# A change to a kernel

A Trainium2 kernel in raw Bass. Each change is traced through the code before it is run; then its result is given, and at the end why.

## The inputs

From the reference program:

~~~python
kernel_name = 'mk_recurrent_d2_jaxref_r8_3ac51d'
~~~

The reference program's inputs, by name, type and shape:

~~~text
L0_attn_x: float32 [8, 512, 128]
L0_attn_W: float32 [128, 384]
L0_attn_b: float32 [384]
L0_ffn_ln_g: float32 [128]
L0_ffn_ln_b: float32 [128]
L0_ffn_aw1: float32 [128, 512]
L0_ffn_ab1: float32 [512]
L0_ffn_aw2: float32 [512, 128]
L0_ffn_ab2: float32 [128]
L0_ffn_gate_w: float32 [128, 6]
L0_ffn_gate_b: float32 [6]
L0_ffn_ew1: float32 [6, 128, 256]
L0_ffn_eb1: float32 [6, 256]
L0_ffn_ew2: float32 [6, 256, 128]
L0_ffn_eb2: float32 [6, 128]
L0_ffn_gens: float32 [4, 128, 128]
L0_ffn_gc_w: float32 [256, 1]
L0_ffn_gc_b: float32 [1]
L1_attn_Mq: float32 [128, 512]
L1_attn_Mk: float32 [128, 512]
L1_attn_Mv: float32 [128, 128]
L1_ffn_Wg: float32 [128, 8]
L1_ffn_bg: float32 [8]
L1_ffn_W1: float32 [8, 128, 512]
L1_ffn_b1: float32 [8, 512]
L1_ffn_W2: float32 [8, 512, 128]
L1_ffn_b2: float32 [8, 128]
~~~

## The kernel

This version passes the check below. Parts that the changes do not touch are left out, as marked.

~~~python
from contextlib import ExitStack
import concourse.bass as bass
from concourse import mybir
F32 = mybir.dt.float32
F32R = mybir.dt.float32r
ALU = mybir.AluOpType
ACT = mybir.ActivationFunctionType
AX = mybir.AxisListType
P = 128
EPS = 1e-5
BIG = 3.0e38
TAYLOR = 12
SQUARE = 4
def recurrent_d2_kernel(nc, x, W, b, ln_g, ln_b, aw1, ab1, aw2, ab2, gate_w, gate_b, ew1, eb1, ew2, eb2,
                        gens, gc_w, gc_b, Mq, Mk, Mv, Wg, bg, W1, b1, W2, b2, out):
    B, T, D = x.shape
    TT = T // P
    NT = B * TT
    AC = aw1.shape[1] // P
    E0, H0 = ew1.shape[0], ew1.shape[2]
    EC = H0 // P
    E1, H1 = W1.shape[0], W1.shape[2]
    HC = H1 // P
    G = gens.shape[0]
    HEADS = 8
    KS = Mq.shape[1] // HEADS
    HT = T // HEADS
    VD = D // HEADS
    SC0 = float(D) ** -0.5
    SC1 = float(KS) ** -0.5
# ... lines 31 to 35 left out
    with ExitStack() as ctx:
        def sb(name, shape, dt=F32):
            return ctx.enter_context(nc.sbuf_tensor(name, shape, dt))
        early = ctx.enter_context(ExitStack())
        def sbe(name, shape, dt=F32):
            return early.enter_context(nc.sbuf_tensor(name, shape, dt))
        def sem(name):
            return ctx.enter_context(nc.semaphore(name))
        x_all = sb("x_all", [P, NT, D])
        ident = sb("ident", [P, P])
        cols = sb("cols", [P, ROWS])
        mq_d = sb("mq_d", [P, HEADS, 2, KS])
        mk_d = sb("mk_d", [P, HEADS, 2, KS])
        mv = sb("mv", [P, D])
# ... lines 50 to 52 left out
        xn_all = sb("xn_all", [P, NT, D])
        xn2T = sb("xn2T", [P, B * T])
# ... lines 55 to 65 stand in the diff
        w_qkv = sbe("w_qkv", [P, 3 * D])
        bv_bc = sbe("bv_bc", [P, D])
# ... lines 68 to 86 left out
        bn = sbe("bn", [P, NT, 6])
# ... lines 88 to 91 left out
        psum = [ctx.enter_context(nc.psum_tensor(f"bank{i}", [P, T], F32)) for i in range(8)]
        ld_x = [sem(f"ld_x{i}") for i in range(B)]
        ld_w = sem("ld_w")
        ld_late = sem("ld_late")
# ... lines 96 to 99 left out
        N_LD, N_LATE = 16 * 20, 16 * 10
# ... lines 101 to 111 left out
        def _(sp):
# ... lines 113 to 147 left out
        def _(pool):
# ... lines 149 to 156 left out
            pool.affine_select(out=ident[:, :], in_=ident[:, :], compare_op=ALU.not_equal, fill=1.0,
                               base=0, pattern=[[-1, P]], channel_multiplier=1).then_inc(cst, 1)
            pool.affine_select(out=cmask[:, :], in_=cmask[:, :], compare_op=ALU.is_ge, fill=-9.0e15,
                               base=0, pattern=[[-1, P]], channel_multiplier=1).then_inc(cst, 1)
# ... lines 161 to 175 left out
        def _(pe):
# ... lines 177 to 216 left out
        def _(dve):
# ... lines 218 to 300 left out
        def _(pool):
# ... lines 302 to 312 left out
        def _(pe):
# ... lines 314 to 371 left out
        def _(act):
# ... lines 373 to 376 left out
            with act.Fori(0, LOOPS) as i:
                for par in range(2):
# ... lines 379 to 387 left out
                    for t in range(TT):
# ... lines 389 to 391 left out
                        act.activation(pr[t % 2][:, 0:(t + 1) * P], psum[4 + t % 2][:, 0:(t + 1) * P], ACT.Exp,
                                       bias=nm0[:, t % 2:t % 2 + 1], scale=1.0,
                                       accum_out=z0[:, t % 2:t % 2 + 1]).then_inc(a_p, 1)
        @blk.vector
        def _(dve):
# ... lines 397 to 404 left out
            with dve.Fori(0, LOOPS) as i:
                for par in range(2):
# ... lines 407 to 415 left out
                    dve.tensor_scalar(xn2T[:, bass.ds(bt * T, T)], psum[1][:, :], col(ROW_G), col(ROW_LB),
                                      ALU.mult, ALU.add).then_inc(a_x2T, 1)
                    dve.wait_ge(a_qkv, bt * 3 + 3)
                    dve.tensor_tensor(va[par][:, :, :], psum[2][:, :].rearrange("p (t d) -> p t d", t=TT),
                                      bv_bc[:, :].unsqueeze(1).broadcast_to([P, TT, D]), ALU.add).then_inc(a_v, 1)
                    def top(t):
                        s = psum[4 + t % 2]
                        dve.wait_ge(a_s, bt * TT + t + 1)
                        dve.tensor_tensor(s[:, t * P:(t + 1) * P], s[:, t * P:(t + 1) * P], cmask[:, :],
                                          ALU.add).then_inc(a_dm, 1)
# ... lines 426 to 429 left out
                    def store_turned(t):
# ... lines 431 to 433 left out
                        dve.reciprocal(rz0[:, t % 2:t % 2 + 1], z0[:, t % 2:t % 2 + 1]).then_inc(a_rz, 1)
                    def store_values(t):
                        dve.wait_ge(a_rz, bt * TT + t + 3)
                        dve.wait_ge(a_o, bt * TT + t + 3)
                        dve.tensor_scalar(s_all[:, bass.ds(bt * TT + t, 1), :].rearrange("p a d -> p (a d)"),
                                          psum[VBANK[t % 2]][:, 0:P], rz0[:, t % 2:t % 2 + 1], None,
                                          ALU.mult).then_inc(a_os, 1)
# ... lines 441 to 453 left out
        def _(sp):
            sp.sem_inc(a_keep, 2)
            sp.sem_inc(a_o, 2)
# ... lines 457 to 459 left out
        hid = [sbe(f"hid{i}", [P, T]) for i in range(NU)]
        lg = sbe("lg", [P, TT, E1])
        lg0, oh1, oh2, tie, wf = (sbe(n, [P, TT, E0]) for n in ("lg0", "oh1", "oh2", "tie", "wf"))
# ... lines 463 to 468 stand in the diff
        f_dm = sem("f_dm")
        f_th = sem("f_th")
# ... lines 471 to 491 left out
        f_lg3 = sem("f_lg3")
        f_lgs3 = sem("f_lgs3")
        f_s3 = sem("f_s3")
# ... lines 495 to 497 left out
        mm3, mt3, ve3, r3 = (sbe(n, [P, TT]) for n in ("mm3", "mt3", "ve3", "r3"))
        bn3 = sbe("bn3", [P, TT, 6])
# ... lines 500 to 505 stand in the diff
                pool.wait_ge(f_xs3, bt + 1)
                pool.tensor_copy(xn_all[:, bass.ds(bt * TT, TT), :], xs3[:, :, :]).then_inc(f_k3, 1)
        @blk.tensor
        def _(pe):
            pe.wait_ge(a_os, B * TT + 2)
            pe.wait_ge(a_x2T, B + 1)
            pe.wait_ge(ld_late, N_LATE)
            def next_T(bt):
                pe.wait_ge(f_xs3, bt + 1)
                pe.wait_ge(f_ba, bt + 2)
                for t in range(TT):
                    mm = pe.transpose(psum[7][:, t * P:(t + 1) * P], xs3[:, t, :], ident[:, :])
                mm.then_inc(f_T3, 1)
            def next_scores(bt):
                pe.wait_ge(f_Ts3, bt + 1)
                pe.matmul(psum[7][0:E1, :], wg[:, :], xn2T[:, bass.ds(bt * T, T)], start=True, stop=True)\
                  .then_inc(f_lg3, 1)
            def next_turn(bt):
                pe.wait_ge(f_lgs3, bt + 1)
                for t in range(TT):
                    mm = pe.transpose(psum[7][:, t * P:(t + 1) * P], lgT3[:, t * P:(t + 1) * P], ident[:, :])
                mm.then_inc(f_lg3, 1)
            def batch_products(bt, follow):
# ... lines 529 to 534 left out
                def down(n):
                    pe.wait_ge(f_h, bt * CH + n + 1 + NU)
                    if n < AC:
                        dst, w, first, last = psum[4], w_a2[:, n, :], n == 0, n == AC - 1
                        if first:
                            pe.wait_ge(f_ab, bt + 1)
                    else:
                        e, c = (n - AC) // EC, (n - AC) % EC
                        dst, w, first, last = psum[5 + e % 2], w_e2[:, n - AC, :], c == 0, c == EC - 1
# ... lines 544 to 550 left out
                pe.wait_ge(f_s3, bt + 1)
# ... lines 552 to 584 left out
        def _(act):
# ... lines 586 to 596 left out
            def chunks(bt, follow):
                for n in range(CH):
                    act.wait_ge(f_up, bt * CH + n + 1)
                    act.wait_ge(f_dn, bt * CH + n + 1)
                    act.activation(hid[n % NU][:, :], psum[n % NU][:, :], ACT.Gelu,
                                   bias=col((ROW_AB1 if n < AC else ROW_EB1 - AC) + n), scale=1.0).then_inc(f_h, 1)
# ... lines 603 to 618 left out
        def _(dve):
# ... lines 620 to 644 left out
            def finish(bt, step):
# ... lines 646 to 654 left out
                for t in range(TT):
                    ins = dve.bn_stats(bn3[:, t, :], xt(t))
                step(ins)
                dve.memset(ve3[:, TT // 2:TT], EPS)
                for t in range(TT):
                    ins = dve.bn_aggr(mv3[:, t, :], bn3[:, t, :])
                step(ins)
                dve.tensor_tensor(ve3[:, :], ve3[:, :], mv3[:, :, 1], ALU.add).then_inc(f_v3, 1)
            def next_norm(bt):
# ... lines 664 to 667 left out
                for t in range(TT):
                    ins = dve.tensor_scalar(xs3[:, t, :], xt(t), mv3[:, t, 0:1], r3[:, t:t + 1],
# ... lines 670 to 686 left out
            def batch_steps(bt, base, follow):
# ... lines 688 to 716 left out
                def take_expert(e):
# ... lines 718 to 720 left out
                    for t in range(TT):
                        y = psum[5 + e % 2][:, t * P:(t + 1) * P]
                        if e:
                            ins = dve.scalar_tensor_tensor(acc[:, t, :], y, wf[:, t, e:e + 1], acc[:, t, :],
                                                           ALU.mult, ALU.add)
                        else:
                            ins = dve.tensor_scalar(acc[:, t, :], y, wf[:, t, 0:1], None, ALU.mult)
# ... lines 728 to 730 left out
                dve.tensor_tensor(abel[:, :, :], psum[4][:, :].rearrange("p (t d) -> p t d", t=TT),
                                  ab2_bc[:, :].unsqueeze(1).broadcast_to([P, TT, D]), ALU.add).then_inc(f_ab, 1)
# ... lines 733 to 735 left out
                dve.tensor_tensor(acc[:, :, :], acc[:, :, :], psum[7][:, :].rearrange("p (t d) -> p t d", t=TT),
                                  ALU.add).then_inc(f_ba, 1)
# ... lines 738 to 752 left out
                step(dve.tensor_tensor(tb[:, :, :], acc[:, :, :], abel[:, :, :], ALU.subtract))
                dve.tensor_reduce(gz[:, :], ta[:, :, :], AX.X, ALU.add).then_inc(f_gz, 1)
# ... lines 755 to 757 left out
            with dve.Fori(1, B) as bt:
                assert batch_steps(bt, bt * per + (first - per), True) == per
            step, _ = chain(first + (B - 1) * per)
# ... lines 761 to 766 left out
        NB = -(-(NT + E1 - 1) // 3) * 3
        BB = NB // 3
        x_sorted = nc.dram_tensor("x_sorted", [NB * P, D], F32).ap()
        y_sorted = nc.dram_tensor("y_sorted", [NB * P, D], F32).ap()
        b1_bc = sb("b1_bc", [P, E1, H1])
        b2_bc = sb("b2_bc", [P, E1, D])
        zero = sb("zero", [P, D])
        tri = sb("tri", [P, P])
# ... lines 775 to 789 stand in the diff
        t_cst = sem("t_cst")
        t_z = sem("t_z")
        t_mm = sem("t_mm")
        t_c = sem("t_c")
# ... lines 794 to 813 stand in the diff
        xg = [row(0), row(1)]
        xgT = row(2)
        ys = [row(3), row(4)]
        hs, hT = row(5, HC), row(5 + HC, HC)
        yg, th3, ob = (part(5 + 2 * HC + i * TT, TT) for i in range(3))
        slot_b = sb("slot_b", [P, TT], mybir.dt.uint32)
# ... lines 820 to 825 stand in the diff
        n_s = sem("n_s")
        n_mx = sem("n_mx")
        n_e = sem("n_e")
# ... lines 829 to 834 stand in the diff
        m_Ts = sem("m_Ts")
        m_up = sem("m_up")
        m_hs = sem("m_hs")
        m_hT = sem("m_hT")
        m_h = sem("m_h")
# ... lines 840 to 843 left out
        g_y = sem("g_y")
        g_th = sem("g_th")
# ... lines 846 to 867 stand in the diff
            turns.setdefault(AT[j] - 2, []).append((j, XT))
            turns.setdefault(AT[j], []).append((j, UP))
            turns.setdefault((AT + [TURNS - 2])[j + 1] + 1, []).append((j, DN))
            turns.setdefault(AT[j] + 2, []).append((j, HTR))
# ... lines 872 to 882 stand in the diff
            pool.wait_ge(f_dn, B * CH + NU)
            pool.wait_ge(f_s3, B + 2)
            pool.memset(zero[:, :], 0.0).then_inc(t_z, 1)
            pool.memset(ones[:, :], 1.0).then_inc(t_cst, 1)
            pool.memset(reset[:, :, :], 1.0).then_inc(t_cst, 1)
            pool.iota(thr[:, :], pattern=[[P, NT]], base=0, channel_multiplier=0,
                      allow_small_or_imprecise_dtypes=True).then_inc(t_cst, 1)
            pool.iota(blk_no[:, :], pattern=[[1, NB]], base=0, channel_multiplier=0,
                      allow_small_or_imprecise_dtypes=True).then_inc(t_cst, 1)
            pool.wait_ge(t_cst, 4)
# ... lines 893 to 902 stand in the diff
                    pool.wait_ge(n_av, bt * ST + n + 1)
                    pool.tensor_tensor(vs[n % PB][:, :], vt[:, n % TT, :, :].rearrange("p j d -> p (j d)"),
                                       rz[:, n % PB:n % PB + 1].broadcast_to([P, D]), ALU.mult).then_inc(n_vs, 1)
                    if kind == NONE:
                        if n == 0:
                            pool.wait_ge(t_slot, 1)
                            pool.wait_ge(t_z, 1 + 16)
                        pool.indirect_dma_start(
                            out=x_sorted, out_offset=bass.IndirectOffsetOnAxis(ap=slot[:, n:n + 1], axis=0),
                            in_=xn_all[:, n, :], in_offset=None).then_inc(t_sc, 16)
                    if kind == SUMS and n in (0, ST // 2):
                        k = (bt - 4) * 2 + n // (ST // 2)
                        if n == 0:
                            for par in range(2):
                                pool.wait_ge(m_st[par], 16 * 3 * uses(par)[1] + 16)
                        pool.wait_ge(g_o, k + 1)
                        pool.tensor_copy(slot_b[:, :], slot[:, bass.ds(k * TT, TT)]).then_inc(g_sl, 1)
                    if kind == SUMS and n in (1, ST // 2 + 1):
                        for t in range(TT):
                            pool.indirect_dma_start(
                                out=yg[:, t, :], out_offset=None, in_=y_sorted,
                                in_offset=bass.IndirectOffsetOnAxis(ap=slot_b[:, t:t + 1], axis=0)).then_inc(g_y, 16)
            layer1(pool, body)
        @blk.tensor
        def _(pe):
            pe.wait_ge(t_cst, 6)
# ... lines 929 to 972 stand in the diff
                        n, per = uses(j)
                        pe.wait_ge(m_ld[j % 2], 16 * (n + 1) + 16 * per * (bt - 1))
                        pe.wait_ge(m_y, k + (2 if j == 0 else 1))
                        pe.transpose(psum[6][:, 0:P], xg[j % 2][:, :], ident[:, :]).then_inc(m_T, 1)
# ... lines 977 to 990 stand in the diff
                        pe.wait_ge(m_h, k + 2)
                        if j == BB - 1:
# ... lines 993 to 995 left out
                        for c in range(HC):
                            mm = pe.matmul(psum[6][:, 0:D], hT[:, c * P:(c + 1) * P],
# ... lines 998 to 1034 stand in the diff
                        act.wait_ge(m_T, k + 1 + 1)
                        act.wait_ge(m_up, k + 1)
                        act.activation(xgT[:, :], psum[6][:, 0:P], ACT.Copy).then_inc(m_Ts, 1)
# ... lines 1038 to 1067 stand in the diff
            dve.wait_ge(f_k3, B + 1)
            dve.wait_ge(t_cst, 6)
            dve.wait_ge(f_oh3, B)
            made = [0]
            def then(ins):
                ins.then_inc(t_c, 1)
                made[0] += 1
                dve.wait_ge(t_c, made[0])
            per_e = lambda a: a.unsqueeze(2).broadcast_to([P, E1, NT])
# ... lines 1077 to 1142 stand in the diff
                        e = dve.value_load(ex[0:1, bass.ds(k, 1)], min_val=0, max_val=E1 - 1)
                        dve.wait_ge(m_up, k + 1 + 1)
                        dve.wait_ge(m_hT, k + 1)
                        dve.tensor_tensor(hs[:, :], psum[4][:, :], b1_bc[:, bass.ds(e, 1), :].rearrange("p a h -> p (a h)"),
                                          ALU.add).then_inc(m_hs, 1)
                    elif stage == DN:
                        e = dve.value_load(ex[0:1, bass.ds(k, 1)], min_val=0, max_val=E1 - 1)
                        n, per = uses(j)
                        dve.wait_ge(m_st[j % 2], 16 * (n + 1) + 16 * per * (bt - 1))
                        dve.wait_ge(m_dn, k + 1 + 1)
# ... lines 1153 to 1186 stand in the diff
            sp.sem_inc(g_st, 16)
            for par in range(2):
                sp.sem_inc(m_st[par], 16)
            for s_ in (m_T, m_up, m_hT):
                sp.sem_inc(s_, 1)
            sp.wait_ge(f_x1, B)
            sp.wait_ge(f_dn, B * CH + NU)
            sp.wait_ge(f_k3, B + 1)
            sp.dma_start(b1_bc[:, :, :], b1.rearrange("e h -> (e h)").partition_broadcast(P)).then_inc(ld_b, 16)
            sp.dma_start(b2_bc[:, :, :], b2.rearrange("e d -> (e d)").partition_broadcast(P)).then_inc(ld_b, 16)
            sp.wait_ge(t_z, 1)
            sp.dma_start(x_sorted.rearrange("(k p) d -> p k d", p=P), zero[:, :].unsqueeze(1).broadcast_to([P, NB, D]))\
              .then_inc(t_z, 16)
            sp.wait_ge(t_sc, 16 * NT)
# ... lines 1201 to 1203 left out
            with sp.Fori(1, 4) as bt:
                def load(j):
                    k = (bt - 1) * BB + j
                    sp.wait_ge(m_T, k + (1 if j == 0 else 0))
                    sp.dma_start(xg[j % 2][:, :], flat(xs_v[:, bass.ds(k, 1), :])).then_inc(m_ld[j % 2], 16)
                load(0)
                load(1)
                for j in range(BB):
                    k = (bt - 1) * BB + j
                    if j + 2 < BB:
                        load(j + 2)
                    sp.wait_ge(m_y, k + 1 + 2)
                    sp.dma_start(flat(ys_v[:, bass.ds(k, 1), :]), ys[j % 2][:, :]).then_inc(m_st[j % 2], 16)
            ov = out.rearrange("b (t p) d -> p (b t) d", p=P)
            with sp.Fori(0, B) as k:
                sp.wait_ge(g_o, k + 2)
                sp.dma_start(ov[:, bass.ds(k * TT, TT), :], ob[:, :, :]).then_inc(g_st, 16)
            sp.wait_ge(g_st, 16 * B + 16)
# ... lines 1222 to 1226 left out
def kernel(**inputs):
# ... lines 1228 to 1233 left out
    for name in _INS:
        a = _np.ascontiguousarray(inputs[name])
        arrays[f"in_{name}_dram"] = a
        args.append(nc.dram_tensor(f"in_{name}_dram", a.shape, _mybir.dt.from_np(a.dtype), kind="ExternalInput").ap())
    for i, (shape, dtype) in enumerate(_OUTS):
        dt = _mybir.dt.from_np(_np.dtype(dtype))
        args.append(nc.dram_tensor(f"out_{i}_dram", shape, dt, kind="ExternalOutput").ap())
# ... lines 1241 to 1244 left out
~~~

## The check

Each version is built for the chip and then run in the instruction-level simulator with its race detector on. The run must end, and the outputs must be finite and agree with the reference within bounds. A version can fail by a data race, a semaphore race, a deadlock, NaN or inf, wrong values, a read of memory that it has not written, or a refusal by the build. The simulator fills memory that was never written with NaN and refuses most reads of bytes that still belong to an earlier tile.

## Change 1, to the kernel above

~~~diff
--- before.py
+++ after.py
@@ -55,11 +55,11 @@
         oh_all = sb("oh_all", [P, NT, E1])
         w_2 = sb("w_2", [P, E1 * HC, D])
         b2_sb = sb("b2_sb", [E1, D])
-        lgT = sb("lgT", [P, T])
-        lgT3 = sb("lgT3", [P, T])
         rev = sb("rev", [P, TT, E1])
         half_neg = sb("half_neg", [P, NT])
         s_all = sbe("s_all", [P, NT, D])
+        lgT = sbe("lgT", [P, T])
+        lgT3 = sbe("lgT3", [P, T])
         cmask = sbe("cmask", [P, P])
         rows = sbe("rows", [ROWS, P])
         bqs = sbe("bqs", [P, 1])
@@ -463,6 +463,7 @@
         m1, m2, dm, th, w1t, w2t, gz, gt = (sbe(n, [P, TT]) for n in ("m1", "m2", "dm", "th", "w1t", "w2t", "gz", "gt"))
         wT = sbe("wT", [E1, T])
         acc, abel, ta, tb, tanh_r = (sbe(n, [P, TT, D]) for n in ("acc", "abel", "ta", "tb", "tanh_r"))
+        mq_ok = sem("mq_ok")
         f_lg = sem("f_lg")
         f_lgs = sem("f_lgs")
         f_c = sem("f_c")
@@ -500,6 +501,8 @@
         mv3 = sbe("mv3", [P, TT, 2])
         @blk.gpsimd
         def _(pool):
+            pool.wait_ge(ld_late, N_LATE)
+            pool.tensor_scalar(mq_d[:, :, :, :], mq_d[:, :, :, :], SC1, None, ALU.mult).then_inc(mq_ok, 1)
             with pool.Fori(0, B) as bt:
                 pool.wait_ge(f_v3, bt + 1)
                 pool.tensor_tensor(r3[:, :], ve3[:, :], half_neg[:, 0:TT], ALU.pow).then_inc(f_r3, 1)
@@ -775,15 +778,10 @@
         ones = sb("ones", [P, P])
         thr = sb("thr", [P, NT])
         blk_no = sb("blk_no", [P, NB])
-        reset = sb("reset", [P, E1, NT])
-        run = sb("run", [P, E1, NT])
-        off = sb("off", [P, E1, NT])
         cnt = sb("cnt", [P, E1])
-        gtk = sb("gtk", [P, E1, NT])
         nblk, end, beg = (sb(n, [P, E1]) for n in ("nblk", "end", "beg"))
         slot_f = sb("slot_f", [P, NT])
         slot = sb("slot", [P, NT], mybir.dt.uint32)
-        leb = sb("leb", [P, NB, E1])
         ex_f = sb("ex_f", [P, NB])
         ex = sb("ex", [P, NB], mybir.dt.int32)
         ld_b = sem("ld_b")
@@ -794,20 +792,26 @@
         t_slot = sem("t_slot")
         t_ex = sem("t_ex")
         t_sc = sem("t_sc")
-        NS = 4
+        NS = 3
         ST = HEADS * TT
-        U_V, U_QK = 0, 4
-        U_S = U_QK + 2 * HEADS
-        qh = sb("qh", [P, HEADS, T], F32R)
-        ql = sb("ql", [P, HEADS, T], F32R)
-        kk = sb("kk", [P, HEADS, HEADS, HT], F32R)
+        SH = ST // 2
+        HH = HEADS // 2
+        TH = T // 2
+        LAG = 4
+        PB = 8
+        hi = [sb(f"hi{i}", [P, 2, HH, HEADS, HT], F32R) for i in range(2)]
+        ql = [sb(f"ql{i}", [P, HH, HEADS, HT], F32R) for i in range(2)]
         vt = sb("vt", [P, TT, HEADS, VD])
-        PB = 4
+        vt_next = sb("vt_next", [P, TT, HEADS, VD])
+        oT = sb("oT", [P, T])
         pb = [sb(f"pb{i}", [P, T]) for i in range(PB)]
+        view = lambda i, a, n: pb[i][:, a * n * E1:(a + 1) * n * E1]
+        run, off = (view(PB - 1, a, NT).rearrange("p (e t) -> p e t", e=E1) for a in range(2))
+        gtk, reset = (view(PB - 2, a, NT).rearrange("p (e t) -> p e t", e=E1) for a in range(2))
+        leb = view(PB - 3, 0, NB).rearrange("p (k e) -> p k e", e=E1)
         vs = [sb(f"vs{i}", [P, D]) for i in range(PB)]
         nmx, zz, rz = (sb(n, [P, PB]) for n in ("nmx", "zz", "rz"))
         xd = sb("xd", [P, HEADS, 2, HT])
-        x1T = xd[:, :, 0, :]
         s1 = sb("s1", [P, NT, D])
         part = lambda a, n: xn_all[:, a:a + n, :]
         row = lambda a, n=1: part(a, n).rearrange("p a d -> p (a d)")
@@ -820,6 +824,7 @@
         n_xd = sem("n_xd")
         n_V = sem("n_V")
         n_Vs = sem("n_Vs")
+        n_vt = sem("n_vt")
         n_qk = sem("n_qk")
         n_hi = sem("n_hi")
         n_lo = sem("n_lo")
@@ -829,6 +834,8 @@
         n_rz = sem("n_rz")
         n_vs = sem("n_vs")
         n_av = sem("n_av")
+        n_oT = sem("n_oT")
+        n_T = sem("n_T")
         n_s1 = sem("n_s1")
         m_ld = [sem(f"m_ld{i}") for i in range(2)]
         m_T = sem("m_T")
@@ -846,22 +853,35 @@
         g_c = sem("g_c")
         g_o = sem("g_o")
         g_st = sem("g_st")
-        def ring_free(eng, bt, use):
-            u = use - NS
-            if u < U_V:
-                eng.wait_ge(n_e, bt * ST + NS)
-            elif u < U_V + 2:
-                eng.wait_ge(n_Vs, bt * 2 + u - U_V + 1)
-            elif u < U_QK:
-                eng.wait_ge(n_e, bt * ST + NS)
-            elif u < U_S:
-                eng.wait_ge(n_lo, bt * 2 * HEADS + u - U_QK + 1)
+        PAIR, HEADS_T, V_NEXT = range(3)
+        SIDE = [[(0, PAIR), (2, PAIR), (4, PAIR), (5, HEADS_T), (6, PAIR), (8, PAIR), (10, PAIR), (12, PAIR),
+                 (13, PAIR)],
+                [(0, PAIR), (2, PAIR), (4, PAIR), (5, HEADS_T), (6, PAIR), (8, PAIR), (9, V_NEXT), (10, PAIR),
+                 (11, V_NEXT), (12, PAIR), (13, PAIR)]]
+        SIDE_USES = []
+        side = {}
+        for hb in range(2):
+            for i, what in SIDE[hb]:
+                num = sum(1 for w, _ in SIDE_USES if w == what)
+                side[hb * SH + i] = (what, num, len(SIDE_USES))
+                SIDE_USES.append((what, num))
+        side_bank = lambda place: psum[(3, 5)[place % 2]]
+        PAIRS = 2 * HEADS
+        def side_free(eng, bt, place, last):
+            q = place - 2
+            what, num = SIDE_USES[q]
+            if last and num >= HEADS or last and what == V_NEXT:
+                eng.wait_ge(n_lo, PAIRS * B)
+            elif what == PAIR:
+                eng.wait_ge(n_lo, bt * PAIRS + HEADS + num + 1 - (PAIRS if q < 0 else 0))
+            elif what == V_NEXT:
+                eng.wait_ge(n_Vs, bt * 2 + 2 + num + 1)
             else:
-                eng.wait_ge(n_e, bt * ST + u - U_S + 1 + NS)
+                eng.wait_ge(n_s1, bt * 2 + num + 1)
         NONE, BLOCKS, SUMS = range(3)
-        SUM_AT = ST // 2 - 2
-        TURNS = 2 * (ST + 2)
-        AT = [2 + j * (TURNS - 9) // (BB - 1) for j in range(BB)]
+        SUM_AT = (SH - 2, ST - 2)
+        TURNS = 2 * ST
+        AT = [2 + j * (TURNS - 7) // (BB - 1) for j in range(BB)]
         XT, UP, HTR, DN = range(4)
         turns = {}
         for j in range(BB):
@@ -872,11 +892,15 @@
         def uses(j):
             return j // 2, (BB + 1) // 2 if j % 2 == 0 else BB // 2
         def layer1(eng, body):
-            body(0, NONE)
+            body(0, NONE, False)
+            eng.wait_ge(t_ex, 1)
             with eng.Fori(1, 4) as bt:
-                body(bt, BLOCKS)
-            with eng.Fori(4, B) as bt:
-                body(bt, SUMS)
+                body(bt, BLOCKS, False)
+            with eng.Fori(4, B - 1) as bt:
+                body(bt, SUMS, False)
+            body(B - 1, SUMS, True)
+        def half_tokens(bt, p):
+            return bass.ds(bt * T + TH * (1 + p // HEADS), TH)
         @blk.gpsimd
         def _(pool):
             pool.wait_ge(f_x1, B)
@@ -893,10 +917,13 @@
             pool.memset(reset[:, :, 0:1], 0.0).then_inc(t_cst, 1)
             pool.affine_select(out=tri[:, :], in_=ones[:, :], compare_op=ALU.is_gt, fill=0.0, base=0,
                                pattern=[[1, P]], channel_multiplier=-1).then_inc(t_cst, 1)
-            def body(bt, kind):
+            def body(bt, kind, last):
                 for n in range(ST):
                     if n == 0:
                         pool.wait_ge(n_Vs, bt * 2 + 2)
+                        pool.wait_ge(n_vs, bt * ST + PB)
+                        pool.tensor_copy(vt[:, :, :, :], vt_next[:, :, :, :]).then_inc(n_vt, 1)
+                        pool.wait_ge(n_vt, bt + 1)
                     if kind == SUMS and n in (1, ST // 2 + 1):
                         pool.wait_ge(g_sl, (bt - 4) * 2 + n // (ST // 2) + 1)
                     pool.wait_ge(n_rz, bt * ST + n + 1)
@@ -929,44 +956,69 @@
             pe.wait_ge(f_s3, B + 2)
             pe.wait_ge(f_oh3, B)
             for i, w in enumerate((tri, ones)):
-                mm = pe.matmul(psum[4 + i][:, 0:E1 * NT], w[:, :], oh_all[:, :, :].rearrange("p t e -> p e t"),
+                mm = pe.matmul(psum[4][:, i * E1 * NT:(i + 1) * E1 * NT], w[:, :], oh_all[:, :, :].rearrange("p t e -> p e t"),
                                start=True, stop=True)
             mm.then_inc(t_mm, 1)
-            def body(bt, kind):
-                pe.wait_ge(n_xd, bt + 1)
-                for j in range(HEADS):
-                    if j % 4 == 0:
-                        ring_free(pe, bt, U_V + j // 4)
-                    mm = pe.matmul(psum[(U_V + j // 4) % NS][:, j % 4 * P:(j % 4 + 1) * P],
-                                   xd[:, j, :, :].rearrange("p a k -> p (a k)"), mv[:, :], start=True, stop=True)
-                    if j % 4 == 3:
-                        mm.then_inc(n_V, 1)
-                for u in range(2 * HEADS):
-                    w = (mq_d, mk_d)[u % 2]
-                    ring_free(pe, bt, U_QK + u)
-                    pe.matmul(psum[(U_QK + u) % NS][:, :], w[:, u // 2, :, :].rearrange("p a k -> p (a k)"), x1T,
-                              start=True, stop=True).then_inc(n_qk, 1)
+            def pair(bank, g, tokens):
+                for i, w in enumerate((mq_d, mk_d)):
+                    mm = pe.matmul(bank[:, i * TH:(i + 1) * TH], w[:, g, :, :].rearrange("p a k -> p (a k)"),
+                                   xn2T[:, tokens], start=True, stop=True)
+                mm.then_inc(n_qk, 1)
+            def v_part(bank, v):
+                for j in range(HH):
+                    mm = pe.matmul(bank[:, j * P:(j + 1) * P], xd[:, v * HH + j, :, :].rearrange("p a k -> p (a k)"),
+                                   mv[:, :], start=True, stop=True)
+                mm.then_inc(n_V, 1)
+            def turn_heads(bank, t):
+                pe.wait_ge(n_oT, t + 1)
+                for h in range(HH):
+                    mm = pe.transpose(bank[:, h * P:(h + 1) * P], oT[:, h * P:(h + 1) * P], ident[:, :])
+                mm.then_inc(n_T, 1)
+            def value(bt, n):
+                h, m = n % ST // TT, n % TT
+                pe.wait_ge(n_vs, bt * ST + n + 1 + PB)
+                if n % SH == 0:
+                    pe.wait_ge(n_oT, bt * 2 + n // SH + 1)
+                for c in range(TT):
+                    mm = pe.matmul(psum[7][c * 2 * VD:(c + 1) * 2 * VD, h % HH * P:(h % HH + 1) * P],
+                                   vs[n % PB][:, c * 2 * VD:(c + 1) * 2 * VD], pb[n % PB][:, c * P:(c + 1) * P],
+                                   start=(n % SH == 0), stop=(m == TT - 1), skip_group_check=True)
+                mm.then_inc(n_av, 1)
+            pe.wait_ge(n_xd, 1)
+            pe.wait_ge(mq_ok, 1)
+            for v in range(2):
+                v_part(side_bank(v), v)
+            for g in range(HEADS):
+                if g < 2:
+                    pe.wait_ge(n_Vs, g + 1)
+                else:
+                    pe.wait_ge(n_lo, g - 1)
+                pair(side_bank(g), g, bass.ds(0, TH))
+            def body(bt, kind, last):
                 def score(n):
                     h, m = n // TT, n % TT
-                    if n == 0:
-                        pe.wait_ge(n_lo, (bt + 1) * 2 * HEADS)
-                    ring_free(pe, bt, U_S + n)
-                    keys = kk[:, h, 2 * m:2 * m + 2, :].rearrange("p a k -> p (a k)")
-                    for i, q in enumerate((qh, ql)):
-                        mm = pe.matmul(psum[(U_S + n) % NS][:, :], keys, q[:, :, h * HT:(h + 1) * HT],
+                    if n % SH == 0:
+                        pe.wait_ge(n_lo, bt * PAIRS + HEADS * (n // SH + 1))
+                    before = n - NS if n >= NS else max(range(n, ST, NS)) - ST
+                    pe.wait_ge(n_e, bt * ST + before + 1 + NS)
+                    par, h = h // HH, h % HH
+                    keys = hi[par][:, 1, h, 2 * m:2 * m + 2, :].rearrange("p a k -> p (a k)")
+                    for i, q in enumerate((hi[par][:, 0, h, :, :], ql[par][:, h, :, :])):
+                        mm = pe.matmul(psum[n % NS][:, :], keys, q.rearrange("p g k -> p (g k)"),
                                        start=(i == 0), stop=(i == 1))
                     mm.then_inc(n_s, 1)
-                def value(n):
-                    h, m = n // TT, n % TT
-                    pe.wait_ge(n_vs, bt * ST + n + 1 + PB)
-                    if n % (4 * TT) == 0:
-                        pe.wait_ge(n_s1, bt * (HEADS // 4) + h // 4 + 1)
-                    for c in range(TT):
-                        o = h % 4 * P + c * 2 * VD
-                        mm = pe.matmul(psum[7][:, o:o + 2 * VD], pb[n % PB][:, c * P:(c + 1) * P],
-                                       vs[n % PB][:, c * 2 * VD:(c + 1) * 2 * VD],
-                                       start=(n % (4 * TT) == 0 and c == 0), stop=(m == TT - 1), skip_group_check=True)
-                    mm.then_inc(n_av, 1)
+                def beside(n):
+                    what, num, place = side[n]
+                    if what == PAIR and not (last and num >= HEADS):
+                        side_free(pe, bt, place, last)
+                        pair(side_bank(place), num % HEADS, half_tokens(bt, num))
+                    elif what == V_NEXT and not last:
+                        side_free(pe, bt, place, last)
+                        pe.wait_ge(n_xd, bt + 2)
+                        v_part(side_bank(place), num)
+                    elif what == HEADS_T and not (kind == NONE and num == 0):
+                        side_free(pe, bt, place, last)
+                        turn_heads(side_bank(place), bt * 2 + num)
                 def block(j, stage):
                     k = (bt - 1) * BB + j
                     if stage == XT:
@@ -977,14 +1029,13 @@
                     elif stage == UP:
                         e = pe.value_load(ex[0:1, bass.ds(k, 1)], min_val=0, max_val=E1 - 1)
                         pe.wait_ge(m_Ts, k + 1)
-                        pe.wait_ge(m_hs, k + 1)
+                        pe.wait_ge(m_h, k + 1)
                         pe.matmul(psum[4][:, :], xgT[:, :], w_1[:, bass.ds(e, 1), :].rearrange("p a h -> p (a h)"),
                                   start=True, stop=True).then_inc(m_up, 1)
                     elif stage == HTR:
                         pe.wait_ge(m_hs, k + 2)
-                        pe.wait_ge(m_h, k + 1)
                         for c in range(HC):
-                            mm = pe.transpose(psum[5][:, c * P:(c + 1) * P], hs[:, c * P:(c + 1) * P], ident[:, :])
+                            mm = pe.transpose(psum[4][:, c * P:(c + 1) * P], hs[:, c * P:(c + 1) * P], ident[:, :])
                         mm.then_inc(m_hT, 1)
                     else:
                         e = pe.value_load(ex[0:1, bass.ds(k, 1)], min_val=0, max_val=E1 - 1)
@@ -998,37 +1049,48 @@
                                            w_2[:, bass.ds(e * HC + c, 1), :].rearrange("p a d -> p (a d)"),
                                            start=(c == 0), stop=(c == HC - 1))
                         mm.then_inc(m_dn, 1)
-                for n in range(ST + 2):
-                    if n < ST:
-                        score(n)
+                for n in range(ST):
+                    score(n)
+                    if n in side:
+                        beside(n)
                     for half in range(2):
                         for j, stage in turns.get(2 * n + half, []) if kind == BLOCKS else []:
                             block(j, stage)
-                        if n >= 2 and half == 0:
-                            value(n - 2)
-            pe.wait_ge(t_ex, 1)
+                        if half == 0 and not (kind == NONE and n < LAG):
+                            value(bt, n - LAG)
             layer1(pe, body)
+            for n in range(-LAG, 0):
+                value(B, n)
+            pe.wait_ge(n_s1, B * 2)
+            pe.wait_ge(n_lo, B * PAIRS)
+            turn_heads(side_bank(0), B * 2)
         @blk.scalar
         def _(act):
             act.sem_inc(n_e, NS)
+            act.sem_inc(n_oT, 1)
             act.sem_inc(m_y, 2)
             act.sem_inc(m_h, 1)
             act.sem_inc(m_dn, 1)
             act.wait_ge(f_x1, B)
             act.wait_ge(f_dn, B * CH + NU)
             act.wait_ge(f_s3, B + 2)
-            def body(bt, kind):
+            def tokens_twice(bt):
+                act.wait_ge(n_V, bt * 2)
                 act.activation(xd[:, :, :, :], xn2T[:, bass.ds(bt * T, T)].rearrange("p (j k) -> p j k", j=HEADS)
                                .unsqueeze(2).broadcast_to([P, HEADS, 2, HT]), ACT.Copy).then_inc(n_xd, 1)
-                for u in range(2 * HEADS):
-                    act.wait_ge(n_qk, bt * 2 * HEADS + u + 1)
-                    bank = psum[(U_QK + u) % NS]
-                    if u % 2 == 0:
-                        ins = act.activation(qh[:, u // 2, :], bank[:, :], ACT.Copy, scale=SC1)
-                    else:
-                        ins = act.activation(kk[:, :, u // 2, :], bank[:, :].rearrange("p (h k) -> p h k", h=HEADS),
-                                             ACT.Copy)
-                    ins.then_inc(n_hi, 1)
+            def round_pair(bank, par, g, done):
+                act.wait_ge(n_qk, done + 1)
+                act.activation(hi[par][:, :, :, g, :], bank[:, :].rearrange("p (s h k) -> p s h k", s=2, h=HH),
+                               ACT.Copy).then_inc(n_hi, 1)
+            def take_values(t):
+                act.wait_ge(n_av, t * SH + PB)
+                act.wait_ge(n_T, t)
+                act.activation(oT[:, :], psum[7][:, :], ACT.Copy).then_inc(n_oT, 1)
+            act.activation(xd[:, :, :, :], xn2T[:, 0:T].rearrange("p (j k) -> p j k", j=HEADS)
+                           .unsqueeze(2).broadcast_to([P, HEADS, 2, HT]), ACT.Copy).then_inc(n_xd, 1)
+            for g in range(HEADS):
+                round_pair(side_bank(g), 0, g, g)
+            def body(bt, kind, last):
                 def block(j, stage):
                     k = (bt - 1) * BB + j
                     if stage == XT:
@@ -1038,30 +1100,36 @@
                     elif stage == HTR:
                         act.wait_ge(m_hT, k + 1 + 1)
                         act.wait_ge(m_dn, k + 1)
-                        act.activation(hT[:, :], psum[5][:, :], ACT.Relu).then_inc(m_h, 1)
+                        act.activation(hT[:, :], psum[4][:, :], ACT.Relu).then_inc(m_h, 1)
                 def tanh_y(k):
                     act.wait_ge(g_y, (k + 1) * 16 * TT)
                     act.wait_ge(g_o, k + 1)
                     act.activation(th3[:, :, :], yg[:, :, :], ACT.Tanh, scale=0.5).then_inc(g_th, 1)
-                for n in range(ST + 2):
-                    if n < ST:
-                        act.wait_ge(n_mx, bt * ST + n + 1)
-                        act.wait_ge(n_av, bt * ST + n + 1)
-                        act.activation(pb[n % PB][:, :], psum[(U_S + n) % NS][:, :], ACT.Exp,
-                                       bias=nmx[:, n % PB:n % PB + 1], scale=1.0,
-                                       accum_out=zz[:, n % PB:n % PB + 1]).then_inc(n_e, 1)
+                for n in range(ST):
+                    act.wait_ge(n_mx, bt * ST + n + 1)
+                    act.wait_ge(n_av, bt * ST + n + 1)
+                    act.activation(pb[n % PB][:, :], psum[n % NS][:, :], ACT.Exp,
+                                   bias=nmx[:, n % PB:n % PB + 1], scale=1.0,
+                                   accum_out=zz[:, n % PB:n % PB + 1]).then_inc(n_e, 1)
+                    what, num, place = side.get(n, (None, 0, 0))
+                    if what == PAIR and not (last and num >= HEADS):
+                        round_pair(side_bank(place), (1 + num // HEADS) % 2, num % HEADS, bt * PAIRS + HEADS + num)
+                    if n % SH == LAG - 1 and not (kind == NONE and n < SH):
+                        take_values(bt * 2 + n // SH)
+                    if n == SH // 2 and not last:
+                        tokens_twice(bt + 1)
                     for half in range(2):
                         for j, stage in turns.get(2 * n + half, []) if kind == BLOCKS else []:
                             block(j, stage)
-                    if kind == SUMS and n == SUM_AT:
-                        tanh_y((bt - 4) * 2)
-                if kind == SUMS:
-                    tanh_y((bt - 4) * 2 + 1)
+                    if kind == SUMS and n in SUM_AT:
+                        tanh_y((bt - 4) * 2 + n // SH)
             layer1(act, body)
+            take_values(B * 2)
         @blk.vector
         def _(dve):
             dve.sem_inc(n_av, PB)
             dve.sem_inc(n_s1, 1)
+            dve.sem_inc(n_T, 1)
             dve.sem_inc(m_hs, 1)
             dve.sem_inc(g_o, 1)
             dve.wait_ge(f_dn, B * CH + NU)
@@ -1077,66 +1145,83 @@
             et = lambda a: a[:, :, :].rearrange("p e t -> p (e t)")
             dve.wait_ge(t_mm, 1)
             pre = psum[4][:, 0:E1 * NT]
-            tot = psum[5][:, 0:E1 * NT]
-            then(dve.tensor_tensor_scan(et(run), et(reset), tot, 0.0, ALU.mult, ALU.add))
-            then(dve.tensor_tensor(et(off), et(run), tot, ALU.subtract))
-            then(dve.tensor_tensor(et(off), et(off), pre, ALU.add))
-            then(dve.tensor_copy(cnt[:, :], run[:, :, NT - 1]))
-            then(dve.tensor_tensor(gtk[:, :, :], per_e(cnt[:, :]), thr[:, :].unsqueeze(1).broadcast_to([P, E1, NT]),
-                                   ALU.is_gt))
-            then(dve.tensor_reduce(nblk[:, :], gtk[:, :, :], AX.X, ALU.add))
-            then(dve.tensor_tensor_scan(end[:, :], ones[:, 0:E1], nblk[:, :], 0.0, ALU.mult, ALU.add))
-            then(dve.tensor_tensor(beg[:, :], end[:, :], nblk[:, :], ALU.subtract))
-            then(dve.tensor_scalar(beg[:, :], beg[:, :], float(P), None, ALU.mult))
-            then(dve.tensor_tensor(off[:, :, :], off[:, :, :], per_e(beg[:, :]), ALU.add))
-            then(dve.tensor_tensor(off[:, :, :], off[:, :, :], oh_all[:, :, :].rearrange("p t e -> p e t"), ALU.mult))
-            then(dve.tensor_reduce(slot_f[:, :], off[:, :, :].rearrange("p e t -> p t e"), AX.X, ALU.add))
-            dve.tensor_copy(slot[:, :], slot_f[:, :]).then_inc(t_slot, 1)
-            then(dve.tensor_tensor(leb[:, :, :], end[:, :].unsqueeze(1).broadcast_to([P, NB, E1]),
-                                   blk_no[:, :].unsqueeze(2).broadcast_to([P, NB, E1]), ALU.is_le))
-            then(dve.tensor_reduce(ex_f[:, :], leb[:, :, :], AX.X, ALU.add))
-            then(dve.tensor_scalar(ex_f[:, :], ex_f[:, :], float(E1 - 1), None, ALU.min))
-            dve.tensor_copy(ex[:, :], ex_f[:, :]).then_inc(t_ex, 1)
-            dve.wait_ge(t_ex, 1)
+            tot = psum[4][:, E1 * NT:2 * E1 * NT]
+            def counts():
+                then(dve.tensor_tensor_scan(et(run), et(reset), tot, 0.0, ALU.mult, ALU.add))
+                then(dve.tensor_tensor(et(off), et(run), tot, ALU.subtract))
+                then(dve.tensor_tensor(et(off), et(off), pre, ALU.add))
+                then(dve.tensor_copy(cnt[:, :], run[:, :, NT - 1]))
+                then(dve.tensor_tensor(gtk[:, :, :], per_e(cnt[:, :]),
+                                       thr[:, :].unsqueeze(1).broadcast_to([P, E1, NT]), ALU.is_gt))
+            def first_blocks():
+                then(dve.tensor_reduce(nblk[:, :], gtk[:, :, :], AX.X, ALU.add))
+                then(dve.tensor_tensor_scan(end[:, :], ones[:, 0:E1], nblk[:, :], 0.0, ALU.mult, ALU.add))
+                then(dve.tensor_tensor(beg[:, :], end[:, :], nblk[:, :], ALU.subtract))
+                then(dve.tensor_scalar(beg[:, :], beg[:, :], float(P), None, ALU.mult))
+            def slots():
+                then(dve.tensor_tensor(off[:, :, :], off[:, :, :], per_e(beg[:, :]), ALU.add))
+                then(dve.tensor_tensor(off[:, :, :], off[:, :, :], oh_all[:, :, :].rearrange("p t e -> p e t"),
+                                       ALU.mult))
+                then(dve.tensor_reduce(slot_f[:, :], off[:, :, :].rearrange("p e t -> p t e"), AX.X, ALU.add))
+                dve.tensor_copy(slot[:, :], slot_f[:, :]).then_inc(t_slot, 1)
+            def block_experts():
+                then(dve.tensor_tensor(leb[:, :, :], end[:, :].unsqueeze(1).broadcast_to([P, NB, E1]),
+                                       blk_no[:, :].unsqueeze(2).broadcast_to([P, NB, E1]), ALU.is_le))
+                then(dve.tensor_reduce(ex_f[:, :], leb[:, :, :], AX.X, ALU.add))
+                then(dve.tensor_scalar(ex_f[:, :], ex_f[:, :], float(E1 - 1), None, ALU.min))
+                dve.tensor_copy(ex[:, :], ex_f[:, :]).then_inc(t_ex, 1)
+            def store_v(bank, v, done):
+                dve.wait_ge(n_V, done + 1)
+                src = bank[:, :].rearrange("p (j m r d) -> p m j r d", j=HH, m=TT, r=2)
+                for r in range(2):
+                    ins = dve.tensor_copy(vt_next[r * HT:(r + 1) * HT, :, v * HH:(v + 1) * HH, :],
+                                          src[r * HT:(r + 1) * HT, :, :, r, :])
+                ins.then_inc(n_Vs, 1)
+            def rest_of_pair(bank, par, g, done):
+                dve.wait_ge(n_hi, done + 1)
+                parts = bank[:, :].rearrange("p (s h k) -> p s h k", s=2, h=HH)
+                dve.tensor_tensor(ql[par][:, :, g, :], parts[:, 0], hi[par][:, 0, :, g, :].bitcast(F32), ALU.subtract)
+                low = hi[par][KS:P, 1, :, g, :]
+                dve.tensor_tensor(low, parts[KS:P, 1], low.bitcast(F32), ALU.subtract).then_inc(n_lo, 1)
+            def take_heads(bank, t):
+                dve.wait_ge(n_T, t + 1)
+                src = bank[:, :].rearrange("p (a b c j d) -> p b a c j d", a=2, b=2, c=TT, j=2)
+                for half in range(2):
+                    for j in range(2):
+                        ins = dve.tensor_copy(
+                            s1[half * HT:(half + 1) * HT, bass.ds(t * 2 - 2, 2), :]
+                            .rearrange("p a (c j d) -> p a c j d", c=TT, j=2)[:, :, :, j, :],
+                            src[j * HT:(j + 1) * HT, half, :, :, j, :])
+                ins.then_inc(n_s1, 1)
+            for v in range(2):
+                store_v(side_bank(v), v, v)
+            for g in range(HEADS):
+                rest_of_pair(side_bank(g), 0, g, g)
+                if g in (1, 3, 5, 7):
+                    (counts, first_blocks, slots, block_experts)[g // 2]()
             dve.wait_ge(ld_b, 32)
-            def body(bt, kind):
-                for i in range(2):
-                    dve.wait_ge(n_V, bt * 2 + i + 1)
-                    src = psum[(U_V + i) % NS][:, :].rearrange("p (j m r d) -> p m j r d", j=4, m=TT, r=2)
-                    for r in range(2):
-                        ins = dve.tensor_copy(vt[r * HT:(r + 1) * HT, :, 4 * i:4 * i + 4, :],
-                                              src[r * HT:(r + 1) * HT, :, :, r, :])
-                    ins.then_inc(n_Vs, 1)
-                for u in range(2 * HEADS):
-                    dve.wait_ge(n_hi, bt * 2 * HEADS + u + 1)
-                    bank = psum[(U_QK + u) % NS]
-                    if u % 2 == 0:
-                        ins = dve.scalar_tensor_tensor(ql[:, u // 2, :], bank[:, :], SC1, qh[:, u // 2, :].bitcast(F32),
-                                                       ALU.mult, ALU.subtract)
-                    else:
-                        low = kk[KS:P, :, u // 2, :]
-                        ins = dve.tensor_tensor(low, bank[KS:P, :].rearrange("p (h k) -> p h k", h=HEADS),
-                                                low.bitcast(F32), ALU.subtract)
-                    ins.then_inc(n_lo, 1)
+            def sum_up(k):
+                dve.wait_ge(g_th, k + 1)
+                dve.wait_ge(n_s1, k * 2 + 3)
+                dve.wait_ge(g_st, k * 16 + 16)
+                rows = bass.ds(k * TT, TT)
+                dve.scalar_tensor_tensor(ob[:, :, :], th3[:, :, :], 1.0, yg[:, :, :], ALU.add, ALU.mult)\
+                   .then_inc(g_c, 1)
+                dve.wait_ge(g_c, k * 2 + 1)
+                dve.scalar_tensor_tensor(ob[:, :, :], ob[:, :, :], 0.5, s1[:, rows, :], ALU.mult, ALU.mult)\
+                   .then_inc(g_c, 1)
+                dve.wait_ge(g_c, k * 2 + 2)
+                dve.tensor_tensor(ob[:, :, :], ob[:, :, :], x_all[:, rows, :], ALU.add).then_inc(g_o, 1)
+            def body(bt, kind, last):
                 def maxima(n):
                     dve.wait_ge(n_s, bt * ST + n + 1)
                     dve.wait_ge(n_e, bt * ST + n + 1)
-                    dve.tensor_reduce(nmx[:, n % PB:n % PB + 1], psum[(U_S + n) % NS][:, :], AX.X, ALU.max,
+                    dve.tensor_reduce(nmx[:, n % PB:n % PB + 1], psum[n % NS][:, :], AX.X, ALU.max,
                                       negate=True).then_inc(n_mx, 1)
                 def inverse(n):
                     dve.wait_ge(n_e, bt * ST + n + 1 + NS)
                     dve.wait_ge(n_vs, bt * ST + n + 1)
                     dve.reciprocal(rz[:, n % PB:n % PB + 1], zz[:, n % PB:n % PB + 1]).then_inc(n_rz, 1)
-                def take_heads(g):
-                    dve.wait_ge(n_av, bt * ST + (g + 1) * 4 * TT + PB)
-                    src = psum[7][:, :].rearrange("p (a b c j d) -> p b a c j d", a=2, b=2, c=TT, j=2)
-                    for half in range(2):
-                        for j in range(2):
-                            ins = dve.tensor_copy(
-                                s1[half * HT:(half + 1) * HT, bass.ds(bt * TT + 2 * g, 2), :]
-                                .rearrange("p a (c j d) -> p a c j d", c=TT, j=2)[:, :, :, j, :],
-                                src[j * HT:(j + 1) * HT, half, :, :, j, :])
-                    ins.then_inc(n_s1, 1)
                 def block(j, stage):
                     k = (bt - 1) * BB + j
                     if stage == UP:
@@ -1153,34 +1238,31 @@
                         dve.tensor_tensor(ys[j % 2][:, :], psum[6][:, 0:D],
                                           b2_bc[:, bass.ds(e, 1), :].rearrange("p a d -> p (a d)"), ALU.add)\
                            .then_inc(m_y, 1)
-                def sum_up(k, base):
-                    dve.wait_ge(g_th, k + 1)
-                    dve.wait_ge(n_s1, k * 2 + 3)
-                    dve.wait_ge(g_st, k * 16 + 16)
-                    rows = bass.ds(k * TT, TT)
-                    dve.scalar_tensor_tensor(ob[:, :, :], th3[:, :, :], 1.0, yg[:, :, :], ALU.add, ALU.mult)\
-                       .then_inc(g_c, 1)
-                    dve.wait_ge(g_c, base + 1)
-                    dve.scalar_tensor_tensor(ob[:, :, :], ob[:, :, :], 0.5, s1[:, rows, :], ALU.mult, ALU.mult)\
-                       .then_inc(g_c, 1)
-                    dve.wait_ge(g_c, base + 2)
-                    dve.tensor_tensor(ob[:, :, :], ob[:, :, :], x_all[:, rows, :], ALU.add).then_inc(g_o, 1)
-                for n in range(ST + 2):
-                    if n < ST:
-                        maxima(n)
-                    if 1 <= n <= ST:
+                for n in range(ST):
+                    maxima(n)
+                    if n or not kind == NONE:
                         inverse(n - 1)
+                    what, num, place = side.get(n - 1, (None, 0, 0))
+                    if what == PAIR and not (last and num >= HEADS):
+                        rest_of_pair(side_bank(place), (1 + num // HEADS) % 2, num % HEADS, bt * PAIRS + HEADS + num)
+                    what, num, place = side.get(n, (None, 0, 0))
+                    if what == V_NEXT and not last:
+                        if num == 0:
+                            dve.wait_ge(n_vt, bt + 1)
+                        store_v(side_bank(place), num, bt * 2 + 2 + num)
+                    elif what == HEADS_T and not (kind == NONE and num == 0):
+                        take_heads(side_bank(place), bt * 2 + num)
                     for half in range(2):
                         for j, stage in turns.get(2 * n + half, []) if kind == BLOCKS else []:
                             block(j, stage)
-                    if n == 4 * TT + 1:
-                        take_heads(0)
-                    if kind == SUMS and n == SUM_AT:
-                        sum_up((bt - 4) * 2, (bt - 4) * 4)
-                take_heads(1)
-                if kind == SUMS:
-                    sum_up((bt - 4) * 2 + 1, (bt - 4) * 4 + 2)
+                    if kind == SUMS and n in SUM_AT and not (last and n > SH):
+                        sum_up((bt - 4) * 2 + n // SH)
             layer1(dve, body)
+            dve.wait_ge(n_e, B * ST + NS)
+            dve.wait_ge(n_vs, B * ST)
+            dve.reciprocal(rz[:, PB - 1:PB], zz[:, PB - 1:PB]).then_inc(n_rz, 1)
+            take_heads(side_bank(0), B * 2)
+            sum_up(B - 1)
         @blk.sync
         def _(sp):
             sp.sem_inc(n_vs, PB)
~~~

### Trace

1. Hunks in order.
 - lgT and lgT3 move from `sb` to `sbe`, directly after s_all.
 - Semaphore mq_ok is new. Pool scales mq_d in place after ld_late.
 - reset, run, off, gtk and leb lose their own tensors and become views of pb[5..7].
 - NS goes 4→3 and PB 4→8. qh, ql and kk become hi[2] and ql[2]. vt_next and oT are new, and so are n_vt, n_oT and n_T.
 - ring_free becomes side_free over banks 3 and 5, with a SIDE table. TURNS and AT change, and layer1 peels B-1.
 - Pool copies vt_next to vt.
 - PE: counts go to psum[4] only, the values come out transposed into psum[7], heads are turned back through a side bank, and HTR uses psum[4].
 - ACT: tokens_twice, round_pair, take_values. DVE: store_v, rest_of_pair, take_heads, with the slot work placed between pairs.

2. Sizes. A bank is [P, T] fp32 in 2 KiB, so T=512 and TT=4. sum_up covers k=(bt-4)*2+{0,1} for B batches, so B=8 and NT=32. D=128, VD=16, HT=64, KS=64. hs is psum[4][:, :] plus a row of b1_bc, so H1=512 and HC=4. Two count blocks of E1*32 fit in psum[4] only if E1≤8. With E1=8: NB=39, BB=13, ST=32, SH=16, HH=4, TH=256.

3. Do the views fit? run and off are 256 columns each of pb[7]; gtk and reset likewise of pb[6]; leb is 312 columns of pb[5]. ACT's first Exp into pb[5] waits n_mx 6, and DVE issues maxima(5) only after block_experts has ended in `t_ex`. Each slot step waits on t_c. slot itself has its own tensor. Closed.

4. mq_d scaling: SC1=1/8 is exact, it runs on SBUF, and PE waits `mq_ok` before its first pair. The DMA order rests on ld_late; whether mq_d is among those loads is in left-out lines. Dropping `scale=SC1` and the SC1 multiply in ql matches it.

5. SIDE table. The first half has PAIR at 0,2,4,6,8,10,12,13 and HEADS_T at 5, places 0..8. The second half has 11 uses, places 9..19. The total of 20 is even, so bank parity carries over the trips. Place 0 has q=-2, so SIDE_USES[18] is PAIR 14, and the wait is n_lo ≥ bt*16+8+15-16 = bt*16+7. At bt=0 that is prologue pair 6, on bank 3, as place 0 is. Middle: place 9 has q=7, PAIR 6, needing bt*16+15, the bank's previous user. HEADS_T waits its predecessor pair likewise, and a later user waits n_s1 ≥ bt*2+num+1, with one initial increment. These hold.

6. hi reuse. Pair num<8 fills hi[1] for tokens bt*T+256 on, read by scores 16..31 after n_lo ≥ bt*16+16. Overwriting hi[1] at n=0 of the next batch waits n_qk from PE, which issued that pair after score 31 of the previous batch; matmuls complete in program order per the Trainium skill's TensorE page. Pairs 8..15 fill hi[0] after score 16, so scores 0..15 are past. Closed.

7. Score banks: n<3 uses before = max(range(n,32,3))-32. For n=0 that is -2 and n_e ≥ bt*32-2+1+3. ACT increments n_e 3 first, so at bt=0 the wait of 2 is met at once. At bt=1 it asks for Exp 30 of batch 0, the last user of bank 0. n=1 gives -1 and n=2 gives -3. All correct.

8. Values. `value(bt, n-4)` in batch bt uses n_vs ≥ bt*32+n-4+1+8. Output rows c*32 to c*32+31 are quadrant c. start is set at n%16==0 for each c, clearing that quadrant's bits, and the later heads overwrite clear columns; this agrees with the has_written rules of the Trainium skill's PSUM page. take_values waits n_av ≥ t*16+8, which is t halves done. PE restarts bank 7 only after n_oT for that copy: value(bt,0) needs bt*2+1, initial 1 plus 2bt copies. Order holds without a cycle, since ACT takes at n%16==3 and PE needs it at n%16==4.

9. vt: Pool waits n_Vs ≥ bt*2+2 and copies, and DVE's V_NEXT store waits n_vt ≥ bt+1. xd rewriting waits n_V ≥ bt*2 with bt+1 passed in, so both earlier parts have been read. Closed.

10. Blocks on psum[4]: UP now waits m_h ≥ k+1, so ACT's Relu of the prior block has read bank 4. HTR waits m_hs ≥ k+2, so DVE has read UP's result. Closed.

11. Space, since the change is plainly tight. x_all, xn_all, xn2T, s1, w_2 and (left out, presumed) w_1 are 6×16384. mq_d and mk_d are 8192, b1_bc 16384, b2_bc 4096, hi 32768, ql 16384, vt and vt_next 4096, oT 2048, pb 16384, vs 4096, xd 4096, giving 206848. Small tensors add about 5.4 KB, about 212300 bytes before cols and wg. The space is about 208 KiB, about 212,800 bytes. It appears to fit narrowly; left-out lines prevent a final sum.

12. Who takes over the bytes of lgT and lgT3? The early region begins with s_all, NT*D*4 = 16384 bytes, then lgT 2048, then lgT3 2048. After early ends, the first `sb` tensors are b1_bc, E1*H1*4 = 16384 bytes, and b2_bc, 8*128*4 = 4096 bytes. If the stack reuses the region from its base, b2_bc lands exactly on lgT and lgT3. Before, those 4096 bytes were cmask, rows, bqs and their neighbours, while lgT3 was permanent.

13. Who orders the b2_bc DMA after the last use of lgT3? SP waits `f_x1` B, `f_dn` B*CH+NU and `f_k3` B+1. f_k3 comes from Pool's `pool.tensor_copy(xn_all..., xs3...)`, which waits only f_xs3 B. PE's next_T(B-1) starts from the same f_xs3, and after it come f_T3, the copy to xn2T, next_scores, the copy into lgT3 (f_lgs3), and then next_turn reads `lgT3[:, t * P:(t + 1) * P]`. None of these feeds f_k3. f_dn belongs to the expert products. The increment of f_x1 is in left-out lines; its name and its place before the norm suggest it precedes f_xs3. The semaphore that covers the turn is f_s3 B+2, which ACT, PE and Pool wait for, but SP has not yet waited at this DMA: `sp.wait_ge(t_z, 1)`, which would carry it, stands after both loads.

14. So the b2 DMA can write lgT3's bytes while the last batch's router logits are written there and read by PE. Queue order on SP gives nothing here.

15. Weighing: rings, side banks, values and slot views close. The space sum is narrow. The exposed place is b2_bc over lgT3, ordered only through f_x1, f_dn and f_k3, none of which follows next_turn(B-1) in the printed lines. The forecast is a data race reported at the end of the first layer; the remaining doubt is the hidden f_x1 line and the exact allocation.

Verdict before the run: it fails with a data race (chance of passing: 35 in 100).

### Result

The version failed with a data race.

~~~text
RaceCondition: Single-core race (core 0)
WRITE(lgT3) without proper synchronization with prior op WRITE(b2_bc) that updates ld_b to 32, but this WRITE only waited on ld_b >= 0. The prior op is SDMA packets on HWDGE queue of SP (qSPDynamicHW) engines 0,1,2,3,4,5,6,7,8,9,10,11,12,13,14,15 (#39 on engine 0).
Prior Instruction I-8692 :  SP DMACopy out=[dt.float32@b2_bc_set:[[1024, 128], [1, 1024]]] in=[dt.float32@in_L1_ffn_b2_dram_set:[[0, 128], [1, 1024]]] queue=qSPDynamicHW mode=Copy oob_is_err=True cce_op=AluOpType.bypass single_packet=False ant_dge_precooked=True  update:S[ld_b]+=16
Current Instruction I-2185 : DVE TensorScalarPtr wait:S[f_lg3]>=15 out=[dt.float32@lgT3_set:[[512, 8], [1, 512]]] in=[dt.float32@bank7_set:[[512, 8], [1, 512]], dt.float32@bg_c_set:[[1, 8], [1, 1]]] op0=AluOpType.add reverse0=False op1=AluOpType.bypass reverse1=False apply_transpose=False is_tensor_scalar_addr=False is_scalar_tensor_tensor=False is_tensor_tensor_scan=False negate_second_output=False  update:S[f_lgs3]++1
~~~

## Trying a fix

Steps 12 to 14 found this fault: I-8692 is the `b2_bc` load, and I-2185, waiting `f_lg3` >= 15, writes `lgT3` in the eighth batch. SP must wait for `f_s3` at `B + 2` before its loads; that count likely follows the last `next_turn`.

~~~diff
--- before.py
+++ after.py
@@ -1275,4 +1275,5 @@
             sp.wait_ge(f_dn, B * CH + NU)
             sp.wait_ge(f_k3, B + 1)
+            sp.wait_ge(f_s3, B + 2)
             sp.dma_start(b1_bc[:, :, :], b1.rearrange("e h -> (e h)").partition_broadcast(P)).then_inc(ld_b, 16)
             sp.dma_start(b2_bc[:, :, :], b2.rearrange("e d -> (e d)").partition_broadcast(P)).then_inc(ld_b, 16)
~~~

The wait puts the `b2_bc` load behind the write of `lgT3` and its turn, as Pool, ACT and PE already do with `f_s3`. It adds no bytes and no increment, and `f_s3` needs nothing from SP's later lines, so no cycle is expected. What remains is a fault that this one hid: other bytes taken over from the early region, such as ACT's first write of `xd` without `f_k3`, or the second layer's new schedule. A pass is likelier than not. Chance of passing: 69 in 100.

The patched version deadlocked.

~~~text
DeadlockException: Deadlock detected!
simulate(): machine quiescent with 41 timeline(s) still parked — deadlock:
  core 0 I-2825: parked on SemWait { wait: SyncWait { sync_type: semaphore, id: 189, ant_name: Some("n_rz"), wait_mode: sem_ge_imm, wait_value: Some(225), wait_reg: None }, receive_overhead_ns: 8 }
  core 0 I-5314: parked on DeviceAcquire { device: Engine { engine: PE, component: WAIT_STAGE }, role: OTHER, parts: DeviceParts { mask: 65535, mode: 0 } }
  core 0 I-5314: parked on SemWait { wait: SyncWait { sync_type: semaphore, id: 185, ant_name: Some("n_lo"), wait_mode: sem_ge_imm, wait_value: Some(128), wait_reg: None }, receive_overhead_ns: 29 }
  core 0 I-5315: parked on DeviceAcquire { device: Engine { engine: PE, component: WAIT_STAGE }, role: OTHER, parts: DeviceParts { mask: 65535, mode: 0 } }
[cut]
~~~

### A second try, on top of the first

The first fault is gone, and one that it hid now shows, again from change 1. PE's I-5314 waits for `n_lo` >= 128, which is `PAIRS * B` in `side_free`; Pool's I-2825 waits for `n_rz` >= 225, the first inverse of batch 7. The message is cut after four entries. In `body(B - 1, SUMS, True)`, place 0 has `q` = -2, so it takes `SIDE_USES[18]`, PAIR 14. That use belongs to batch 6, yet `last and num >= HEADS` treats it as a skipped pair. At `n` = 0 only 8 + 7*16 = 120 pairs are issued; the other eight stand behind this wait. Place 1 (`q` = -1, PAIR 15) has the same slip. The branch must apply only for `q >= 0`; both then take the PAIR branch, asking 119 and 120.

~~~diff
--- before.py
+++ after.py
@@ -871,5 +871,5 @@
             q = place - 2
             what, num = SIDE_USES[q]
-            if last and num >= HEADS or last and what == V_NEXT:
+            if q >= 0 and last and (num >= HEADS or what == V_NEXT):
                 eng.wait_ge(n_lo, PAIRS * B)
             elif what == PAIR:
~~~

Places 0 and 1 of the last batch now wait for counts that batch 6 supplies. Place 12, whose predecessor is a skipped pair of the same batch, still asks 128, and by then 120 + 8 pairs are rounded. The closing counts also meet: `n_s1` reaches 16 before the last turn, `n_av` 264 before the last copy, `n_rz` 256. No bytes are added. The risk left is the unrun tail and the comparison of values, so a pass is likely. Chance of passing: 84 in 100.

The patched version passed the check.

The last run confirms both patched lines together; the patched version was not run on a chip. The first try's run reached batch 7 with no race reported. With the second patch, places 0 and 1 of the last batch no longer ask for 128; later waits that ask for it, such as that of place 12, remain and are met. Each hunk cures its fault, and no part of the change is lost. The `f_s3` wait also holds back the `b1_bc` load, which by the layout of step 12 lands on `s_all`; whether that load needs the wait depends on left-out lines. What increments `f_s3` is left out; the first try called it likely.

## Why change 1 failed

The rule for the first fault comes from the message and the code: the new writer of reused bytes must be ordered after their old users, and between a DMA and engines other than the one that issues it, as here, that takes a semaphore path. Before the change `lgT3` was permanent and shared no bytes, so SP's waits had nothing of it to cover.

The second rule comes from the deadlock: a wait that carries over from the trip before must count what that trip issued, whatever the present trip skips. The earlier kernel had no peeled last trip and no skipped pairs.

A chip could be harmed by the first fault. If the DMA lands before the DVE write, `b2_bc` keeps router logits in place of bias values in eight partitions. If it lands between that write and the read in `next_turn`, the logits are wrong. A DMA that lands after that read does no harm. That is not run.

The trace in hindsight. The forecast of a data race was right. Steps 12 and 13 decided it, by layout and then by following `f_k3` and `f_xs3`.

Step 5 is false at "These hold", and so is step 15 where it says that the side banks close. Step 5 tried bt=0 and the general formula, never `last`, where the test for skipped pairs also catches places 0 and 1, although they reach back into the batch before. The race stopped the first run before that hang; the first try's run showed it.

Step 12 guessed the stack reuse and step 13 the place of `f_x1`. The message confirms the overlap and the missing order. Step 11's narrow space sum is settled, since the version built.

To carry over. When a buffer moves into a region that is freed and reused, find the tensor that lands on its bytes and follow the new writer's waits back to the buffer's last write and read. When a loop's last trip is peeled and skips work, recount each wait that carries over from the trip before.
